# A change to a kernel

A Trainium2 kernel in Tile for eight cores. Each change is traced through the code before it is run; then its result is given, and at the end why.

## The inputs

The reference program's inputs, by name, type and shape, before any split over the cores:

~~~text
x: bfloat16 [4096, 512]
adj: bfloat16 [4096, 4096]
L0_gnn_W: bfloat16 [4, 128, 128]
L0_gnn_V: bfloat16 [4, 2, 128, 1]
L0_gnn_enc_bn_gamma: bfloat16 [512]
L0_gnn_enc_bn_beta: bfloat16 [512]
L0_gnn_enc_mlp_W: bfloat16 [512, 512]
L0_gnn_enc_mlp_b: bfloat16 [512]
L0_gnn_enc_mlp_bn_gamma: bfloat16 [512]
L0_gnn_enc_mlp_bn_beta: bfloat16 [512]
L0_gnn_dec_mlp_W: bfloat16 [512, 512]
L0_gnn_dec_mlp_b: bfloat16 [512]
L0_gnn_dec_mlp_bn_gamma: bfloat16 [512]
L0_gnn_dec_mlp_bn_beta: bfloat16 [512]
L1_gnn_W: bfloat16 [4, 512, 128]
L1_gnn_b: bfloat16 [4, 128]
L1_gnn_a_self: bfloat16 [4, 128]
L1_gnn_a_neigh: bfloat16 [4, 128]
~~~

## The kernel

This version passes the check below. Lines that stand in the diff are not repeated here, as marked.

~~~python
from concourse import mybir
import concourse.bass as bass
from concourse.masks import make_identity
from concourse.kernels.custom_comms.mesh import tile_mesh_allgather_device
F32 = mybir.dt.float32
BF = mybir.dt.bfloat16
I32 = mybir.dt.int32
ACT = mybir.ActivationFunctionType
OP = mybir.AluOpType
AX = mybir.AxisListType
GROUPS = [list(range(8))]
N = 4096
NO = 512
# ... lines 14 to 19 stand in the diff
    rows = (("core_a", "core_b", "hbm"), None)
    return {"x": rows, "adj": rows}
def kernel(tc, ins, outs):
    nc = tc.nc
    out = outs[0]
    import contextlib
    es = contextlib.ExitStack()
    with es:
        sb = es.enter_context(tc.sbuf_pool(name="sb", bufs=1))
        def T(shape, dt, off, name, bufs=1):
            return sb.tile(shape, dt, offset=off, name=name, bufs=bufs)
        m = MISC
        wmT = T([128, 4, 512], BF, m, "wmT")
        Wsb = T([128, 4, 128], BF, m + 4096, "Wsb")
        WT = T([128, 4, 128], BF, m + 5120, "WT")
        rden = T([128, 4, 512], BF, m + 6144, "rden")
        xc = T([128, 4, 512], F32, m + 10240, "xc")
        rhs = T([16, 4, 512], BF, m + 18432, "rhs")
        G = T([16, N], BF, m + 22528, "G")
        cur = [m + 40960]
        def S(shape, dt, name):
            n = 1
            for d in shape[1:]:
                n *= d
            nb = n * (2 if dt == BF else 4)
            t = T(shape, dt, cur[0], name)
            cur[0] += (nb + 31) // 32 * 32
            assert cur[0] <= END, name
# ... lines 48 to 53 stand in the diff
        st = S([128, 8], F32, "st")
        sg = S([128, 8, 8], F32, "sg")
        ac = S([128, 3, 8], F32, "ac")
        nt = S([128, 4, 4], F32, "nt")
        bst = S([128, 4, 6], F32, "bst")
        mv = S([128, 4, 2], F32, "mv")
        lnp = S([128, 2, 4], F32, "lnp")
        flg = S([128, 4], F32, "flg")
# ... lines 62 to 105 stand in the diff
                nc.vector.bn_stats(bst[:, t, :], src[:, t, :])
            for t in range(4):
                nc.vector.bn_aggr(mv[:, t, :], bst[:, t, :])
            rsqrt(lnp[:, 0, :], mv[:, :, 1], 4, 1e-5)
# ... lines 110 to 115 stand in the diff
            sums = nt[:, 0:2, :].rearrange("p a b -> p (a b)").rearrange("p (h k) -> p h k", k=2)
            bcoef = ac[:, k, :].rearrange("p (c h) -> p c h", c=2)
            mean, var = lnp[:, 0, :], lnp[:, 1, :]
# ... lines 119 to 125 stand in the diff
            nc.vector.tensor_tensor(bcoef[:, 1, :], gb[:, 2 * k + 1, :], m4[:], OP.subtract)
            return bcoef
        with tc.psum_pool(name="psA", bufs=1) as ps:
            def P(dt=F32, n=1536):
                return ps.tile([128, n], dt, name="s", tag="s", bufs=2)
            hbf = T([128, 4, 512], BF, W1 + 10240, "hbf")
            hT = T([128, 4, 512], BF, W1 + 14336, "hT")
            xw = T([128, 4, 512], BF, W1 + 18432, "xw")
# ... lines 134 to 204 stand in the diff
                nc.scalar.activation(p[:, 0:n], p[:, 0:n], ACT.Tanh, scale=0.5)
# ... lines 206 to 243 stand in the diff
                    nc.vector.memset(mx, 0.0)
                    for j0, j1 in JG:
                        p, n = scores(h, j0, j1)
                        nc.vector.tensor_scalar(p[:, 0:n], p[:, 0:n], 0.5, 0.5, OP.mult, OP.add)
                        for j in range(j0, j1):
                            q = p[:, (j - j0) * 512:(j - j0 + 1) * 512]
                            nc.vector.tensor_tensor(q, q, adjT[:, j, :], OP.mult)
                            nc.vector.tensor_tensor(mx, q, mx, OP.max)
                    nc.vector.tensor_copy(rden[:, h, :], mx)
                    pt = P(BF, 3072)
                    for t in range(4):
                        nc.tensor.transpose(pt[:, t * 128:(t + 1) * 128], rden[:, h, t * 128:(t + 1) * 128], ident[:])
                    nc.vector.tensor_reduce(m4[:], pt[:, 0:512].rearrange("p (t j) -> p t j", t=4), axis=AX.X, op=OP.max)
                    pm = P()
                    for t in range(4):
                        nc.vector.tensor_scalar(diag[:], ident[:], m4[:, t:t + 1], None, OP.mult)
                        nc.tensor.matmul(pm[:, t * 128:(t + 1) * 128], lhsT=ones[:], rhs=diag[:], start=True, stop=True)
                    nc.vector.tensor_copy(mx, pm[:, 0:512])
                    acc, den = accs()
                    for j0, j1 in JG:
                        p, n = scores(h, j0, j1)
                        nc.vector.tensor_scalar(p[:, 0:n], p[:, 0:n], 0.5, 0.5, OP.mult, OP.add)
                        for j in range(j0, j1):
                            q = p[:, (j - j0) * 512:(j - j0 + 1) * 512]
                            nc.vector.tensor_tensor(q, q, mx, OP.subtract)
                        wv2 = w[h][:, j0:j1, :].rearrange("p j i -> p (j i)")
                        av2 = adjT[:, j0:j1, :].rearrange("p j i -> p (j i)")
                        ev = p[:, 0:n] if h == 3 else wv2
                        nc.scalar.activation(ev, p[:, 0:n], ACT.Exp)
                        nc.vector.tensor_tensor(wv2, ev, av2, OP.mult)
                        accumulate(h, acc, den, j0, j1)
                    finish(h, acc, den)
        with tc.psum_pool(name="psB", bufs=1) as ps:
            def M():
                return ps.tile([128, 1024], F32, name="m", tag="m", bufs=2)
            def A():
                return ps.tile([128, 512], F32, name="a", tag="a", bufs=2)
            def Q(dt=F32, n=512):
                return ps.tile([128, n], dt, name="q", tag="q", bufs=2)
            def bn_local_T():
                for h in range(4):
                    nc.vector.bn_stats(bst[:, h, :], xc[:, h, :])
                for h in range(4):
                    nc.vector.bn_aggr(mv[:, h, :], bst[:, h, :])
                stv = st[:].rearrange("p (h k) -> p h k", k=2)
                nc.vector.tensor_copy(stv[:, :, 0], mv[:, :, 0])
                nc.vector.tensor_tensor(m4[:], mv[:, :, 0], mv[:, :, 0], OP.mult)
                nc.vector.tensor_tensor(stv[:, :, 1], mv[:, :, 1], m4[:], OP.add)
            bn_local_T()
            bm = S([1, 512], BF, "bm")
            nc.sync.dma_start(out=bm[:], in_=ins["L0_gnn_enc_mlp_b"][:].unsqueeze(0))
            c1 = batchnorm_coeffs(0)
            xnT = T([128, 4, 512], BF, MISC + 30720, "xnT")
# ... lines 297 to 303 stand in the diff
                    nc.tensor.matmul(z[:, 0:512], lhsT=ones[0:1, :], rhs=brow[:], start=False, stop=True)
                    for f in range(4):
                        nc.tensor.matmul(z[:, 512 + f * 128:640 + f * 128], lhsT=srcT[:, f, t * 128:(t + 1) * 128], rhs=ident[:], start=True, stop=True)
                    e = T([128, 512], BF, MISC + 34816, "e", bufs=2)
                    a = T([128, 512], F32, MISC + 36864, "a", bufs=2)
# ... lines 309 to 314 stand in the diff
                p = Q()
                for k, v in enumerate((src, sq)):
                    for h in range(4):
                        for t in range(4):
# ... lines 319 to 327 stand in the diff
            ycT = T([128, 4, 512], BF, MISC + 30720, "ycT")
# ... lines 329 to 335 stand in the diff
                yf = T([128, 512], F32, MISC + 14336, "yf", bufs=2)
                y = T([128, 512], BF, MISC + 22528, "y", bufs=2)
                nc.vector.tensor_tensor(yf[:], acc[:], rden[:, h, :], OP.mult)
                nc.vector.tensor_scalar(y[:], yf[:], c2[:, 0, h:h + 1], c2[:, 1, h:h + 1], OP.mult, OP.add)
                p2 = Q()
                nc.tensor.matmul(p2[:], lhsT=WT[:, h, :], rhs=y[:], start=True, stop=True)
                e = T([128, 512], BF, MISC + 34816, "e2", bufs=2)
                a = T([128, 512], F32, MISC + 36864, "a2", bufs=2)
                nc.scalar.activation(e[:], p2[:], ACT.Exp)
                nc.vector.tensor_scalar(a[:], p2[:], 0.0, -1.0, OP.max, OP.add)
                nc.vector.scalar_tensor_tensor(ycT[:, h, :], e[:], 1.0, a[:], OP.min, OP.add)
            wd = T([128, 4, 512], BF, W0, "wd")
            wdT = T([128, 4, 512], BF, W0 + 4096, "wdT")
            w1s = T([128, 4, 4, 128], BF, W0 + 8192, "w1s")
            w1rep = T([128, 4, 4, 128], BF, W0 + 12288, "w1rep")
            ab = T([128, 2, 4, 128], BF, W0 + 16384, "ab")
            pr = T([128, 4, 128], F32, W0 + 18432, "pr")
            w1a = T([128, 4, 8], BF, W0 + 20480, "w1a")
            w1af = T([128, 4, 8], F32, W0 + 20544, "w1af")
            bb = T([128, 512], BF, W0 + 20672, "bb")
            x = T([128, 4, 512], BF, W0 + 21696, "x")
            bd = T([1, 512], BF, W0 + 25792, "bd")
            nc.sync.dma_start(out=wd[:], in_=ins["L0_gnn_dec_mlp_W"][:, :].rearrange("(t p) f -> p t f", p=128))
            nc.scalar.dma_start(out=bd[:], in_=ins["L0_gnn_dec_mlp_b"][:].unsqueeze(0))
            nc.scalar.dma_start(out=w1s[:].rearrange("p t h o -> p h t o"), in_=ins["L1_gnn_W"][:, :, :].rearrange("h (t p) o -> p h t o", p=128)) if False else [
                nc.scalar.dma_start(out=w1s[:, :, h, :], in_=ins["L1_gnn_W"][h, :, :].rearrange("(t p) o -> p t o", p=128)) for h in range(4)]
            for k, nm in enumerate(["L1_gnn_a_self", "L1_gnn_a_neigh"]):
                nc.sync.dma_start(
                    out=ab[:, k, :, :],
                    in_=ins[nm][:, :].rearrange("h o -> (h o)").unsqueeze(0).to_broadcast([128, 512]).rearrange("p (h o) -> p h o", h=4))
            nc.sync.dma_start(out=bb[:], in_=ins["L1_gnn_b"][:, :].rearrange("h o -> (h o)").unsqueeze(0).to_broadcast([128, 512]))
            nc.sync.dma_start(out=x[:], in_=ins["x"][:, :].rearrange("(t p) f -> p t f", p=128))
            for f in range(4):
                pt = Q(BF, 1024)
                for t in range(4):
                    nc.tensor.transpose(pt[:, t * 128:(t + 1) * 128], wd[:, t, f * 128:(f + 1) * 128], ident[:])
                nc.vector.tensor_copy(wdT[:, f, :], pt[:, 0:512])
                for k in range(2):
                    nc.vector.tensor_tensor(pr[:], w1s[:, f, :, :], ab[:, k, :, :], OP.mult)
                    nc.vector.reduce_sum(w1af[:, f, 4 * k:4 * k + 4], pr[:], axis=AX.X)
# ... lines 376 to 387 stand in the diff
                p = Q()
                for h in range(4):
                    nc.vector.tensor_scalar(dg[:, k, h, :], ident[:], c3[:, k, h:h + 1], None, OP.mult)
                    nc.tensor.matmul(p[:, h * 128:(h + 1) * 128], lhsT=onesf[:], rhs=dg[:, k, h, :], start=True, stop=True)
                nc.vector.tensor_copy(acb[:, k, :], p[:])
            x2 = T([128, 4, 512], F32, W1 + 16896, "x2")
            for t in range(4):
                nc.vector.tensor_tensor(x2[:, t, :], h3[:, t, :], acb[:, 0, :], OP.mult)
                nc.vector.tensor_tensor(x2[:, t, :], x2[:, t, :], acb[:, 1, :], OP.add)
                nc.vector.tensor_tensor(x2[:, t, :], x2[:, t, :], x[:, t, :], OP.add)
            hb = T([128, 4, 512], BF, W1 + 25088, "hb")
            hT2 = T([128, 4, 512], BF, MISC + 30720, "hT2")
            layernorm(x2, hb)
            for f in range(4):
                pt = Q(BF, 1024)
                for t in range(4):
                    nc.tensor.transpose(pt[:, t * 128:(t + 1) * 128], hb[:, t, f * 128:(f + 1) * 128], ident[:])
# ... lines 405 to 415 stand in the diff
                for f in range(4):
                    nc.tensor.matmul(z[:, 512:520], lhsT=hT2[:, f, t * 128:(t + 1) * 128], rhs=w1a[:, f, :], start=f == 0, stop=f == 3)
                nc.vector.tensor_tensor(
                    pay[:, t, 0:520].rearrange("p (h c) -> p h c", h=4)[:, :, 0:128],
# ... lines 420 to 427 stand in the diff
                    nc.tensor.matmul(p[:], lhsT=w1rep[:, f, h, :], rhs=hT2[:, f, :], start=f == 0, stop=f == 3)
# ... lines 429 to 481 stand in the diff
                mb = T([128, 512], BF, W0 + 18432, "mb")
                def logits(h, j):
                    nc.scalar.activation(lg[:], esb[:, h, :], ACT.Prelu, bias=ee[:, j, 4 + h:5 + h], alpha=0.2)
                    nc.vector.tensor_scalar(am[:], adjT[:, j, :], -1.0, None, OP.add)
                    nc.vector.scalar_tensor_tensor(lg[:], am[:], 1e30, lg[:], OP.mult, OP.add)
                for h in range(4):
                    nc.vector.memset(mx[:], -3e38)
                    for j in range(32):
                        logits(h, j)
                        nc.vector.tensor_tensor(mx[:], mx[:], lg[:], OP.max)
                    nc.vector.tensor_copy(mb[:], mx[:])
                    pt = Q(BF, 1024)
                    for t in range(4):
                        nc.tensor.transpose(pt[:, t * 128:(t + 1) * 128], mb[:, t * 128:(t + 1) * 128], ident[:])
                    nc.vector.tensor_reduce(m4[:], pt[:, 0:512].rearrange("p (t j) -> p t j", t=4), axis=AX.X, op=OP.max)
                    pm = Q()
                    for t in range(4):
                        nc.vector.tensor_scalar(diag[:], ident[:], m4[:, t:t + 1], None, OP.mult)
                        nc.tensor.matmul(pm[:, t * 128:(t + 1) * 128], lhsT=ones[:], rhs=diag[:], start=True, stop=True)
                    nc.vector.tensor_copy(mx[:], pm[:])
                    acc = acc1()
                    for jg in range(8):
                        wt = wt1()
                        for jj in range(4):
                            logits(h, jg * 4 + jj)
# ... lines 507 to 518 stand in the diff
~~~

## The check

Each version is built for the chip and then run in the instruction-level simulator with its race detector on. The run must end, and the outputs must be finite and agree with the reference within bounds. A version can fail by a data race, a semaphore race, a deadlock, NaN or inf, wrong values, a read of memory that it has not written, or a refusal by the build. The simulator fills memory that was never written with NaN and refuses most reads of bytes that still belong to an earlier tile. Tile gives a tile its slot at its first write; tiles of one tag take their slots in the order in which the code first writes them, while other ready work may be reordered; a deadlock over slots is found when the kernel is built.

## Change 1, to the kernel above

~~~diff
--- before.py
+++ after.py
@@ -14,6 +14,8 @@
 H = 4
 SAFE_L0 = 60.0
 SAFE_L1 = 25.0
+KINDS = "DDADP"
+JT = [(k % 8) * 4 + k // 8 for k in range(32)]
 W0, W1, W2 = 0, 32768, 65536
 ADJ, VV, MISC, END = 98304, 131072, 165376, 212800
 def input_shard_spec():
@@ -48,6 +50,9 @@
             return t
         ident = S([128, 128], BF, "ident")
         ones = S([128, 128], BF, "ones")
+        onesf = S([128, 128], F32, "onesf")
+        rd4 = S([128, 4], F32, "rd4")
+        good = S([128, 1], F32, "good")
         wf = S([128, 64], BF, "wf")
         sel = S([16, 16], F32, "sel")
         gb = S([128, 6, 4], BF, "gb")
@@ -62,44 +67,46 @@
         flgi = S([1, 2], I32, "flgi")
         diag = S([128, 128], BF, "diag")
         m4 = S([128, 4], F32, "m4")
-        V = T([128, 8, 4, 512], BF, VV, "V")
+        V = [T([128, 8, 512], BF, VV + 8192 * t, "V%d" % t) for t in range(4)]
         adjT = T([128, 32, 512], BF, ADJ, "adjT")
         x = T([128, 4, 512], BF, W1, "x")
-        nc.sync.dma_start(out=x[:], in_=ins["x"][:, :].rearrange("(t p) f -> p t f", p=128))
+        xv = ins["x"][:, :].rearrange("(t p) f -> p t f", p=128)
+        for t in range(4):
+            (nc.sync, nc.scalar)[t % 2].dma_start(out=x[:, t, :], in_=xv[:, t, :])
         adjn = T([128, 4, N], BF, W2, "adjn")
         av = ins["adj"][:, :].rearrange("(t p) j -> p t j", p=128)
         vb = T([128, 4, 2, 128], BF, W1 + 4096, "vb")
         nc.scalar.dma_start(out=Wsb[:], in_=ins["L0_gnn_W"][:, :, :].rearrange("h d e -> d h e"))
-        nc.scalar.dma_start(
+        nc.sync.dma_start(
             out=vb[:],
             in_=ins["L0_gnn_V"][:, :, :, :].rearrange("h k d o -> (o h k d)").unsqueeze(0).to_broadcast([128, 1024]).rearrange("p (h k d) -> p h k d", h=4, k=2),
         )
         wm = T([128, 4, 512], BF, W1 + 6144, "wm")
-        nc.scalar.dma_start(out=wm[:], in_=ins["L0_gnn_enc_mlp_W"][:, :].rearrange("(t p) f -> p t f", p=128))
-        for c in range(4):
-            q = (nc.sync, nc.scalar)[c % 2]
-            q.dma_start(out=adjn[:, :, c * 1024:(c + 1) * 1024], in_=av[:, :, c * 1024:(c + 1) * 1024])
+        for t in range(4):
+            (nc.sync, nc.scalar)[t % 2].dma_start(out=adjn[:, t, :], in_=av[:, t, :])
+        nc.sync.dma_start(out=wm[:], in_=ins["L0_gnn_enc_mlp_W"][:, :].rearrange("(t p) f -> p t f", p=128))
+        make_identity(nc, ident[:])
         for k, nm in enumerate(["enc_bn", "enc_mlp_bn", "dec_mlp_bn"]):
             for q, g in enumerate(["gamma", "beta"]):
                 nc.gpsimd.dma_start(out=gb[:, 2 * k + q, :], in_=ins["L0_gnn_%s_%s" % (nm, g)][:].rearrange("(h p) -> p h", p=128))
-        make_identity(nc, ident[:])
         nc.vector.memset(ones[:], 1.0)
+        nc.vector.memset(onesf[:], 1.0)
+        nc.vector.memset(wf[:], 0.0)
         nc.vector.memset(G[:], 1.0)
-        nc.vector.memset(wf[:], 0.0)
         nc.vector.tensor_add(sel[:, 0:4], ident[0:16, 0:4], ident[0:16, 4:8])
         nc.vector.tensor_add(sel[:, 4:8], ident[0:16, 8:12], ident[0:16, 12:16])
         nc.vector.tensor_add(sel[:, 12:16], ident[0:16, 0:4], ident[0:16, 8:12])
         nc.vector.reduce_sum(sel[:, 8:9], sel[:, 12:16], axis=AX.X)
-        nc.vector.tensor_scalar(sel[:, 9:10], sel[:, 8:9], -1.0, 1.0, OP.mult, OP.add)
+        nc.vector.tensor_scalar(sel[:, 9:10], sel[:, 8:9], 1.0, -1.0, OP.mult, OP.add)
         def rsqrt(dst, src, w, eps):
             v, y, t = nt[:, 0, 0:w], nt[:, 1, 0:w], nt[:, 2, 0:w]
-            nc.vector.tensor_scalar(v, src, eps, None, OP.add)
+            nc.vector.tensor_scalar(v, src, 0.0, eps, OP.max, OP.add)
             nc.vector.tensor_scalar(t.bitcast(I32), v.bitcast(I32), 1, None, OP.logical_shift_right)
             nc.vector.tensor_scalar(y.bitcast(I32), t.bitcast(I32), -1.0, 1597463007.0, OP.mult, OP.add)
-            for it in range(4):
+            for it in range(3):
                 nc.vector.tensor_tensor(t, y, y, OP.mult)
                 nc.vector.scalar_tensor_tensor(t, t, -0.5, v, OP.mult, OP.mult)
-                o = dst if it == 3 else y
+                o = dst if it == 2 else y
                 nc.vector.scalar_tensor_tensor(o, t, 1.5, y, OP.add, OP.mult)
         def layernorm(src, dst):
             for t in range(4):
@@ -110,6 +117,14 @@
             nc.vector.scalar_tensor_tensor(lnp[:, 1, :], mv[:, :, 0], -1.0, lnp[:, 0, :], OP.mult, OP.mult)
             for t in range(4):
                 nc.scalar.activation(dst[:, t, :], src[:, t, :], ACT.Relu, bias=lnp[:, 1, t:t + 1], scale=lnp[:, 0, t:t + 1])
+        def gather_pieces(dst, make, src):
+            with tc.collective(replica_groups=GROUPS, shared_outs=[d[:] for d in dst], sems=4) as cc:
+                incs = []
+                for t in range(4):
+                    make(t)
+                    incs.append(cc.remote_dma_broadcast_einops(dst[t][:], src(t), remote_sem=cc.sems[t], repeat="R p f -> S p R f"))
+                for t in range(4):
+                    cc.wait_inc(cc.sems[t], incs[t], acquire=[dst[t][:]])
         def batchnorm_coeffs(k):
             tile_mesh_allgather_device(tc, sg[:], st[:], "R p f -> S p R f", replica_groups=GROUPS)
             nc.vector.reduce_sum(nt[:, 0:2, :].rearrange("p a b -> p (a b)"), sg[:].rearrange("p r k -> p k r"), axis=AX.X)
@@ -119,7 +134,6 @@
             nc.vector.tensor_scalar(mean, sums[:, :, 0], 0.125, None, OP.mult)
             nc.vector.tensor_tensor(m4[:], mean, mean, OP.mult)
             nc.vector.scalar_tensor_tensor(var, sums[:, :, 1], 0.125, m4[:], OP.mult, OP.subtract)
-            nc.vector.tensor_scalar(var, var, 0.0, None, OP.max)
             rsqrt(m4[:], var, 4, 1e-6)
             nc.vector.tensor_tensor(bcoef[:, 0, :], m4[:], gb[:, 2 * k, :], OP.mult)
             nc.vector.tensor_tensor(m4[:], mean, bcoef[:, 0, :], OP.mult)
@@ -134,71 +148,66 @@
             prod = T([128, 4, 128], F32, W1 + 22528, "prod")
             wv = T([128, 2, 4], F32, W1 + 24576, "wv")
             comb = T([16, 512], BF, W1 + 24640, "comb")
-            lo = T([16, 512], F32, W1 + 25664, "lo")
             hi = T([16, 512], BF, W1 + 27712, "hi")
+            layernorm(x, hbf)
             for k in range(2):
                 nc.vector.tensor_tensor(prod[:], Wsb[:], vb[:, :, k, :], OP.mult)
                 nc.vector.reduce_sum(wv[:, k, :], prod[:], axis=AX.X)
             for g, k in enumerate([1, 1, 0, 0]):
                 nc.vector.tensor_copy(wf[:, 4 * g:4 * g + 52:17], wv[:, k, :])
-            layernorm(x, hbf)
-            def transpose_rows(src, dst):
+            for t in range(4):
+                pt = P(BF, 3072)
                 for f in range(4):
-                    pt = P(BF, 3072)
-                    for t in range(4):
-                        nc.tensor.transpose(pt[:, t * 128:(t + 1) * 128], src[:, t, f * 128:(f + 1) * 128], ident[:])
-                    nc.vector.tensor_copy(dst[:, f, :], pt[:, 0:512])
-            transpose_rows(hbf, hT)
+                    nc.tensor.transpose(pt[:, f * 128:(f + 1) * 128], hbf[:, t, f * 128:(f + 1) * 128], ident[:])
+                nc.vector.tensor_copy(hT[:, :, t * 128:(t + 1) * 128], pt[:, 0:512].rearrange("p (f n) -> p f n", f=4))
             pf = P()
             for h in range(4):
                 nc.tensor.matmul(pf[0:16, 0:512], lhsT=wf[:, 16 * h:16 * h + 16], rhs=hT[:, h, :], start=h == 0, stop=h == 3)
             nc.vector.tensor_copy(hi[:], pf[0:16, 0:512])
-            nc.vector.tensor_tensor(lo[:], pf[0:16, 0:512], hi[:], OP.subtract)
-            nc.vector.tensor_scalar(lo[:], lo[:], sel[:, 9:10], None, OP.mult)
-            nc.vector.scalar_tensor_tensor(comb[:], hi[:], sel[:, 8:9], lo[:], OP.mult, OP.add)
+            nc.vector.scalar_tensor_tensor(comb[:], hi[:], sel[:, 9:10], pf[0:16, 0:512], OP.mult, OP.add)
             tile_mesh_allgather_device(tc, G[0:8, :].rearrange("p (r f) -> p r f", r=8), comb[0:8, :], "R p f -> S p R f", replica_groups=GROUPS)
             for h in range(4):
                 nc.vector.tensor_scalar(rhs[:, h, :], comb[:], sel[:, 4 + h:5 + h], sel[:, h:h + 1], OP.mult, OP.add)
-            for t in range(4):
+            def make_xw(t):
                 px = P()
                 for h in range(4):
                     nc.tensor.matmul(px[:, h * 128:(h + 1) * 128], lhsT=hT[:, h, t * 128:(t + 1) * 128], rhs=Wsb[:, h, :], start=True, stop=True)
                 nc.scalar.copy(xw[:, t, :], px[:, 0:512])
-            tile_mesh_allgather_device(
-                tc, V[:].rearrange("p r t f -> p r (t f)"), xw[:].rearrange("p t f -> p (t f)"), "R p f -> S p R f", replica_groups=GROUPS)
-            for g in range(6):
-                j0, j1 = g * 6, min(32, g * 6 + 6)
-                pt = P(BF, 3072)
-                for j in range(j0, j1):
-                    for t in range(4):
-                        nc.tensor.transpose(pt[:, (j - j0) * 512 + t * 128:(j - j0) * 512 + (t + 1) * 128], adjn[:, t, j * 128:(j + 1) * 128], ident[:])
-                nc.vector.tensor_copy(adjT[:, j0:j1, :].rearrange("p j i -> p (j i)"), pt[:, 0:(j1 - j0) * 512])
+            gather_pieces(V, make_xw, lambda t: xw[:, t, :])
             adjD = nc.dram_tensor("adjD", [128, 32, 512], BF)
-            nc.sync.dma_start(out=adjD[:, :, :], in_=adjT[:])
-            def transpose_w(src, dst):
-                for f in range(4):
-                    pt = P(BF, 3072)
-                    for t in range(4):
-                        nc.tensor.transpose(pt[:, t * 128:(t + 1) * 128], src[:, t, f * 128:(f + 1) * 128], ident[:])
-                    nc.vector.tensor_copy(dst[:, f, :], pt[:, 0:512])
-            transpose_w(wm, wmT)
-            pt = P(BF, 3072)
-            for h in range(4):
-                nc.tensor.transpose(pt[:, h * 128:(h + 1) * 128], Wsb[:, h, :], ident[:])
-            nc.vector.tensor_copy(WT[:].rearrange("p h d -> p (h d)"), pt[:, 0:512])
-            nc.vector.tensor_reduce(flg[0:16, 0:1], G[:], axis=AX.X, op=OP.max, apply_absolute_value=True)
-            nc.vector.tensor_reduce(flg[0:16, 1:2], comb[:], axis=AX.X, op=OP.max, apply_absolute_value=True)
-            nc.vector.tensor_tensor(flg[0:16, 0:1], flg[0:16, 0:1], flg[0:16, 1:2], OP.max)
-            nc.vector.tensor_scalar(diag[0:16, 0:1], flg[0:16, 0:1], SAFE_L0 / 2, None, OP.is_gt)
-            pfl = P()
-            nc.tensor.matmul(pfl[0:32, 0:1], lhsT=ones[0:16, 0:32], rhs=diag[0:16, 0:1], start=True, stop=True)
-            nc.vector.tensor_copy(flgi[0:1, 0:1], pfl[0:1, 0:1])
+            def bank(i, dt, n):
+                return ps.tile([128, n], dt, name=("acc", "den")[i % 2], tag=("acc", "den")[i % 2], bufs=1)
+            def flip_adj(i):
+                pt = bank(i, BF, 1024)
+                for k in range(2):
+                    j = JT[2 * i + k]
+                    for t in range(4):
+                        nc.tensor.transpose(pt[:, k * 512 + t * 128:k * 512 + (t + 1) * 128], adjn[:, t, j * 128:(j + 1) * 128], ident[:])
+                nc.vector.tensor_copy(adjT[:, 2 * i:2 * i + 2, :].rearrange("p j i -> p (j i)"), pt[:])
+            def flip_weights(i):
+                pt = bank(i, BF, 1024)
+                if i < 4:
+                    for t in range(4):
+                        nc.tensor.transpose(pt[:, t * 128:(t + 1) * 128], wm[:, t, i * 128:(i + 1) * 128], ident[:])
+                    nc.vector.tensor_copy(wmT[:, i, :], pt[:, 0:512])
+                else:
+                    for h in range(4):
+                        nc.tensor.transpose(pt[:, h * 128:(h + 1) * 128], Wsb[:, h, :], ident[:])
+                    nc.vector.tensor_copy(WT[:].rearrange("p h d -> p (h d)"), pt[:, 0:512])
+            def check_range():
+                nc.vector.tensor_reduce(flg[0:16, 0:1], G[:], axis=AX.X, op=OP.max, apply_absolute_value=True)
+                nc.vector.tensor_reduce(flg[0:16, 1:2], comb[:], axis=AX.X, op=OP.max, apply_absolute_value=True)
+                nc.vector.tensor_tensor(flg[0:16, 0:1], flg[0:16, 0:1], flg[0:16, 1:2], OP.max)
+                nc.vector.tensor_scalar(diag[0:16, 0:1], flg[0:16, 0:1], SAFE_L0 / 2, None, OP.is_gt)
+                pfl = ps.tile([128, 512], F32, name="den", tag="den", bufs=1)
+                nc.tensor.matmul(pfl[0:32, 0:1], lhsT=ones[0:16, 0:32], rhs=diag[0:16, 0:1], start=True, stop=True)
+                nc.vector.tensor_copy(flgi[0:1, 0:1], pfl[0:1, 0:1])
             w = [T([128, 32, 512], BF, o, "w%d" % k) for k, o in enumerate((W0, W1, W2))] + [adjT]
             JG = [(a, min(32, a + 3)) for a in range(0, 32, 3)]
             def raw(h, j0, j1):
                 p = P()
                 for j in range(j0, j1):
-                    nc.tensor.matmul(p[:, (j - j0) * 512:(j - j0 + 1) * 512], lhsT=G[:, j * 128:(j + 1) * 128], rhs=rhs[:, h, :], start=True, stop=True)
+                    nc.tensor.matmul(p[:, (j - j0) * 512:(j - j0 + 1) * 512], lhsT=G[:, JT[j] * 128:(JT[j] + 1) * 128], rhs=rhs[:, h, :], start=True, stop=True)
                 return p, (j1 - j0) * 512
             def scores(h, j0, j1):
                 p, n = raw(h, j0, j1)
@@ -206,38 +215,62 @@
                 return p, n
             def accumulate(h, acc, den, j0, j1):
                 for j in range(j0, j1):
-                    nc.tensor.matmul(acc[:], lhsT=V[:, j // 4, j % 4, h * 128:(h + 1) * 128], rhs=w[h][:, j, :], start=j == 0, stop=j == 31)
-                    nc.tensor.matmul(den[:], lhsT=ones[:], rhs=w[h][:, j, :], start=j == 0, stop=j == 31)
+                    nc.tensor.matmul(acc[:], lhsT=V[j // 8][:, j % 8, h * 128:(h + 1) * 128], rhs=w[h][:, j, :], start=j == 0, stop=j == 31)
+                    for t in range(4):
+                        nc.tensor.matmul(den[:, t:t + 1], lhsT=w[h][:, j, t * 128:(t + 1) * 128], rhs=ones[:, 0:1],
+                                         start=j == 0 and t == 0, stop=j == 31 and t == 3, skip_group_check=True)
             def finish(h, acc, den):
-                dn = T([128, 512], F32, MISC + 36864, "dn", bufs=2)
-                nc.vector.tensor_copy(dn[:], den[:])
-                nc.vector.tensor_copy(xc[:, h, :], acc[:])
-                nc.vector.reciprocal(dn[:], dn[:])
-                nc.vector.tensor_tensor(xc[:, h, :], xc[:, h, :], dn[:], OP.mult)
-                nc.vector.tensor_copy(rden[:, h, :], dn[:])
+                dn = T([128, 4, 128], F32, MISC + 36864, "dn")
+                rf = T([128, 512], F32, MISC + 38912, "rf")
+                nc.vector.reciprocal(rd4[:], den[:, 0:4])
+                nc.vector.tensor_tensor(dn[:], ident[:].unsqueeze(1).to_broadcast([128, 4, 128]), rd4[:].unsqueeze(2).to_broadcast([128, 4, 128]), OP.mult)
+                rb = ps.tile([128, 512], F32, name="den", tag="den", bufs=1)
+                nc.tensor.matmul(rb[:], lhsT=onesf[:], rhs=dn[:].rearrange("p t i -> p (t i)"), start=True, stop=True)
+                nc.vector.tensor_copy(rf[:], rb[:])
+                nc.vector.tensor_tensor(xc[:, h, :], acc[:], rf[:], OP.mult)
+                nc.vector.tensor_copy(rden[:, h, :], rf[:])
             def accs():
                 return (ps.tile([128, 512], F32, name="acc", tag="acc", bufs=1),
                         ps.tile([128, 512], F32, name="den", tag="den", bufs=1))
             GR = [(h, j0, j1) for h in range(4) for j0, j1 in JG]
+            flips = [lambda i=i: flip_adj(i) for i in range(16)] + [lambda i=i: flip_weights(i) for i in range(5)]
             with tc.manual_schedule(engines={mybir.EngineType.PE, mybir.EngineType.Activation}):
                 pend = [raw(*GR[0]), raw(*GR[1])]
+                todo = []
                 for k, (h, j0, j1) in enumerate(GR):
                     p, n = pend.pop(0)
+                    if k == 0:
+                        for _ in range(4):
+                            flips.pop(0)()
                     nc.scalar.activation(p[:, 0:n], p[:, 0:n], ACT.Tanh, scale=0.5)
                     wv2 = w[h][:, j0:j1, :].rearrange("p j i -> p (j i)")
                     av2 = adjT[:, j0:j1, :].rearrange("p j i -> p (j i)")
-                    ev = p[:, 0:n] if h == 3 else wv2
+                    ev = wv2
+                    if h == 3:
+                        et = T([128, 1536], BF, MISC + 30720, "et", bufs=2)
+                        ev = et[:, 0:n]
                     nc.scalar.activation(ev, p[:, 0:n], ACT.Exp, scale=0.5)
                     nc.vector.tensor_tensor(wv2, ev, av2, OP.mult)
                     if k + 2 < len(GR):
                         pend.append(raw(*GR[k + 2]))
-                    if j0 == 0:
-                        acc, den = accs()
-                    accumulate(h, acc, den, j0, j1)
-                    if j1 == 32:
-                        finish(h, acc, den)
+                    todo.append((h, j0, j1))
+                    if flips:
+                        for _ in range(min(len(flips), 4)):
+                            flips.pop(0)()
+                        if not flips:
+                            nc.sync.dma_start(out=adjD[:, :, :], in_=adjT[:])
+                            check_range()
+                        continue
+                    for _ in range(2 if k + 1 < len(GR) else 9):
+                        if todo:
+                            hh, a0, a1 = todo.pop(0)
+                            if a0 == 0:
+                                acc, den = accs()
+                            accumulate(hh, acc, den, a0, a1)
+                            if a1 == 32:
+                                finish(hh, acc, den)
             bad = nc.values_load(flgi[0:1, 0:1], min_val=0, max_val=128)
-            with tc.If(bad != 0):
+            with tc.If(bad != 0, preferred_fallthrough_block=False):
                 nc.sync.dma_start(out=adjT[:], in_=adjD[:, :, :])
                 for h in range(4):
                     mx = xc[:, h, :]
@@ -297,7 +330,7 @@
             for h in range(4):
                 nc.vector.tensor_scalar(xnT[:, h, :], xc[:, h, :], c1[:, 0, h:h + 1], c1[:, 1, h:h + 1], OP.mult, OP.add)
             def mlp(srcT, wT, brow, dst):
-                for t in range(4):
+                def tile(t):
                     z = M()
                     for f in range(4):
                         nc.tensor.matmul(z[:, 0:512], lhsT=srcT[:, f, t * 128:(t + 1) * 128], rhs=wT[:, f, :], start=f == 0, stop=False)
@@ -309,6 +342,7 @@
                     nc.scalar.activation(e[:], z[:, 0:512], ACT.Exp)
                     nc.vector.scalar_tensor_tensor(a[:], e[:], 1.0, z[:, 512:1024], OP.min, OP.add)
                     nc.vector.scalar_tensor_tensor(dst[:, t, :], z[:, 0:512], 0.0, a[:], OP.max, OP.add)
+                return tile
             def bn_local_N(src, sq):
                 for t in range(4):
                     nc.scalar.activation(sq[:, t, :], src[:, t, :], ACT.Square)
@@ -319,9 +353,7 @@
                             nc.tensor.matmul(p[:, 2 * h + k:2 * h + k + 1], lhsT=v[:, t, h * 128:(h + 1) * 128], rhs=ones[:, 0:1], start=t == 0, stop=t == 3)
                 nc.vector.tensor_scalar(st[:], p[:, 0:8], 1.0 / 512, None, OP.mult)
             h2 = T([128, 4, 512], BF, MISC + 18432, "h2")
-            mlp(xnT, wmT, bm, h2)
-            tile_mesh_allgather_device(
-                tc, V[:].rearrange("p r t f -> p r (t f)"), h2[:].rearrange("p t f -> p (t f)"), "R p f -> S p R f", replica_groups=GROUPS)
+            gather_pieces(V, mlp(xnT, wmT, bm, h2), lambda t: h2[:, t, :])
             sq = T([128, 4, 512], BF, MISC + 10240, "sq")
             bn_local_N(h2, sq)
             c2 = batchnorm_coeffs(1)
@@ -329,7 +361,7 @@
             for h in (3, 0, 1, 2):
                 acc = A()
                 for j in range(32):
-                    nc.tensor.matmul(acc[:], lhsT=V[:, j // 4, j % 4, h * 128:(h + 1) * 128], rhs=w[h][:, j, :], start=j == 0, stop=j == 31)
+                    nc.tensor.matmul(acc[:], lhsT=V[j // 8][:, j % 8, h * 128:(h + 1) * 128], rhs=w[h][:, j, :], start=j == 0, stop=j == 31)
                 if h == 3:
                     adjT = T([128, 32, 512], BF, ADJ, "adjT2")
                     nc.sync.dma_start(out=adjT[:], in_=adjD[:, :, :])
@@ -376,12 +408,12 @@
                 nc.vector.tensor_copy(w1rep[:, f, :, :], w1af[:, f, 0:4].unsqueeze(2).to_broadcast([128, 4, 128]))
             nc.vector.tensor_copy(w1a[:], w1af[:])
             h3 = T([128, 4, 512], BF, W1, "h3")
-            mlp(ycT, wdT, bd, h3)
+            mlp3 = mlp(ycT, wdT, bd, h3)
+            for t in range(4):
+                mlp3(t)
             sq3 = T([128, 4, 512], BF, W1 + 4096, "sq3")
             bn_local_N(h3, sq3)
             c3 = batchnorm_coeffs(2)
-            onesf = T([128, 128], F32, W1 + 8192, "onesf")
-            nc.vector.memset(onesf[:], 1.0)
             dg = T([128, 2, 4, 128], F32, W1 + 8704, "dg")
             acb = T([128, 2, 512], F32, W1 + 12800, "acb")
             for k in range(2):
@@ -405,11 +437,11 @@
                 nc.vector.tensor_copy(hT2[:, f, :], pt[:, 0:512])
             PW = 536
             pay = T([128, 4, PW], BF, W2, "pay")
-            V1 = T([128, 8, 4, PW], BF, VV, "V1")
+            V1 = [T([128, 8, PW], BF, VV + t * 8 * PW * 2, "V1%d" % t) for t in range(4)]
             r = T([128, 4, 512], BF, W2 + 8192, "r")
             esb = T([128, 4, 512], F32, W2 + 12288, "esb")
             nc.vector.memset(pay[:], 1.0)
-            for t in range(4):
+            def make_pay(t):
                 z = M()
                 for f in range(4):
                     nc.tensor.matmul(z[:, 0:512], lhsT=hT2[:, f, t * 128:(t + 1) * 128], rhs=w1s[:, f, :, :].rearrange("p h o -> p (h o)"), start=f == 0, stop=f == 3)
@@ -420,8 +452,7 @@
                     z[:, 0:512].rearrange("p (h c) -> p h c", h=4), bb[:].rearrange("p (h c) -> p h c", h=4), OP.add)
                 nc.vector.tensor_copy(pay[:, t, 520:528], z[:, 512:520])
                 nc.vector.tensor_tensor(pay[:, t, 528:536], z[:, 512:520], pay[:, t, 520:528], OP.subtract)
-            tile_mesh_allgather_device(
-                tc, V1[:].rearrange("p r t f -> p r (t f)"), pay[:].rearrange("p t f -> p (t f)"), "R p f -> S p R f", replica_groups=GROUPS)
+            gather_pieces(V1, make_pay, lambda t: pay[:, t, :])
             for h in range(4):
                 p = Q()
                 for f in range(4):
@@ -429,53 +460,70 @@
                 nc.scalar.activation(r[:, h, :], p[:], ACT.Exp, scale=-0.8)
                 nc.scalar.copy(esb[:, h, :], p[:])
                 nc.vector.tensor_scalar(r[:, h, :], r[:, h, :], 1e20, None, OP.min)
-            Vj = V1[:].rearrange("p r t f -> p (r t) f")
             ee = T([128, 32, 8], F32, W2 + 20480, "ee")
             cl = T([128, 32, 4], F32, W2 + 21504, "cl")
+            ncl = T([128, 32, 4], F32, W2 + 23040, "ncl")
             Bj = T([128, 32, 4], F32, W2 + 22016, "Bj")
             Dj = T([128, 32, 4], F32, W2 + 22528, "Dj")
-            nc.vector.tensor_tensor(ee[:], Vj[:, :, 520:528], Vj[:, :, 528:536], OP.add)
-            nc.vector.tensor_reduce(flg[:, 2:3], ee[:].rearrange("p j k -> p (j k)"), axis=AX.X, op=OP.max, apply_absolute_value=True)
-            nc.vector.tensor_scalar(diag[:, 0:1], flg[:, 2:3], SAFE_L1, None, OP.is_gt)
-            pfl = Q()
-            nc.tensor.matmul(pfl[:, 0:1], lhsT=ones[:], rhs=diag[:, 0:1], start=True, stop=True)
-            nc.vector.tensor_copy(flgi[0:1, 1:2], pfl[0:1, 0:1])
-            nc.vector.tensor_scalar(cl[:], ee[:, :, 4:8], 30.0, -30.0, OP.min, OP.max)
-            nc.scalar.activation(Bj[:], cl[:], ACT.Exp)
-            nc.scalar.activation(Dj[:], cl[:], ACT.Exp, scale=0.2)
-            ob = T([128, 4, 512], BF, W1, "ob")
+            for t in range(4):
+                k = slice(8 * t, 8 * t + 8)
+                nc.vector.tensor_tensor(ee[:, k, :], V1[t][:, :, 520:528], V1[t][:, :, 528:536], OP.add)
+                nc.vector.tensor_scalar(cl[:, k, :], ee[:, k, 4:8], 30.0, -30.0, OP.min, OP.max)
+                nc.vector.tensor_scalar(ncl[:, k, :], cl[:, k, :], -1.0, None, OP.mult)
+                nc.scalar.activation(Bj[:, k, :], cl[:, k, :], ACT.Exp)
+                nc.scalar.activation(Dj[:, k, :], cl[:, k, :], ACT.Exp, scale=0.2)
+            def check_range1():
+                nc.vector.tensor_reduce(flg[:, 2:3], ee[:].rearrange("p j k -> p (j k)"), axis=AX.X, op=OP.max, apply_absolute_value=True)
+                nc.vector.tensor_scalar(diag[:, 0:1], flg[:, 2:3], SAFE_L1, None, OP.is_gt)
+                pfl = Q()
+                nc.tensor.matmul(pfl[:, 0:1], lhsT=ones[:], rhs=diag[:, 0:1], start=True, stop=True)
+                nc.vector.tensor_copy(flgi[0:1, 1:2], pfl[0:1, 0:1])
+                nc.vector.tensor_scalar(good[:], pfl[:, 0:1], 0.0, None, OP.is_equal)
+            ob = T([128, 4, 4, 128], BF, W1, "ob")
             def accumulate1(acc, wt, h, jg):
                 for jj in range(4):
                     j = jg * 4 + jj
                     for t in range(4):
                         nc.tensor.matmul(
-                            acc[:, t // 2, t % 2, 0:129], lhsT=wt[:, jj, t * 128:(t + 1) * 128], rhs=Vj[:, j, h * 130:h * 130 + 129],
+                            acc[:, t // 2, t % 2, 0:129], lhsT=wt[:, jj, t * 128:(t + 1) * 128], rhs=V1[j // 8][:, j % 8, h * 130:h * 130 + 129],
                             start=j == 0 and t % 2 == 0, stop=j == 31 and t % 2 == 1, skip_group_check=True)
-            def finish1(h, acc):
+            def finish1(h, acc, slow=False):
                 o = T([128, 4, 128], F32, W1 + 4096, "of", bufs=2)
                 q = T([128, 4], F32, W1 + 8192, "rd", bufs=2)
+                hs = slice(h * 128, (h + 1) * 128)
                 for t in range(4):
                     nc.vector.reciprocal(q[:, t:t + 1], acc[:, t // 2, t % 2, 128:129])
+                if not slow:
+                    nc.vector.tensor_scalar(q[:], q[:], good[:], None, OP.mult)
                 for t in range(4):
                     nc.scalar.activation(o[:, t, :], acc[:, t // 2, t % 2, 0:128], ACT.Relu, scale=q[:, t:t + 1])
-                nc.gpsimd.tensor_tensor(ob[:, :, h * 128:(h + 1) * 128], o[:], x2[:, :, h * 128:(h + 1) * 128], OP.add)
+                nc.gpsimd.tensor_tensor(x2[:, :, hs] if slow else ob[:, h, :, :], o[:], x2[:, :, hs], OP.add)
             def acc1():
                 return ps.tile([128, 2, 2, 256], F32, name="m", tag="m", bufs=2)
             def wt1():
                 return T([128, 4, 512], BF, W0, "wt", bufs=3)
-            for h in range(4):
+            def fast(h):
                 acc = acc1()
                 for jg in range(8):
                     wt = wt1()
+                    kind = KINDS[(h * 8 + jg) % len(KINDS)]
                     for jj in range(4):
                         j = jg * 4 + jj
-                        nc.vector.tensor_scalar(wt[:, jj, :], r[:, h, :], Dj[:, j, h:h + 1], Bj[:, j, h:h + 1], OP.mult, OP.max)
+                        if kind == "A":
+                            qq = T([128, 512], F32, W2 + 24576, "qq", bufs=2)
+                            nc.scalar.activation(qq[:], esb[:, h, :], ACT.Relu, scale=-1.0, bias=ncl[:, j, h:h + 1])
+                            nc.scalar.activation(wt[:, jj, :], qq[:], ACT.Exp, scale=0.8, bias=cl[:, j, h:h + 1])
+                        else:
+                            eng = nc.vector if kind == "D" else nc.gpsimd
+                            eng.tensor_scalar(wt[:, jj, :], r[:, h, :], Dj[:, j, h:h + 1], Bj[:, j, h:h + 1], OP.mult, OP.max)
                     wt2 = wt[:].rearrange("p j i -> p (j i)")
                     nc.vector.tensor_tensor(wt2, wt2, adjT[:, jg * 4:jg * 4 + 4, :].rearrange("p j i -> p (j i)"), OP.mult)
                     accumulate1(acc, wt, h, jg)
-                finish1(h, acc)
+                return acc
+            acc = fast(0)
+            check_range1()
             bad1 = nc.values_load(flgi[0:1, 1:2], min_val=0, max_val=128)
-            with tc.If(bad1 != 0):
+            with tc.If(bad1 != 0, preferred_fallthrough_block=False):
                 lg = T([128, 512], F32, W0 + 12288, "lg")
                 am = T([128, 512], F32, W0 + 14336, "am")
                 mx = T([128, 512], F32, W0 + 16384, "mx1")
@@ -507,12 +555,20 @@
                             nc.vector.tensor_tensor(lg[:], lg[:], mx[:], OP.subtract)
                             nc.scalar.activation(wt[:, jj, :], lg[:], ACT.Exp)
                         accumulate1(acc, wt, h, jg)
+                    finish1(h, acc, slow=True)
+            og = [T([128, 8, 512], BF, W1 + 9216 + 8192 * k, "og%d" % k, bufs=1) for k in range(2)] + [T([128, 8, 512], BF, W0 + 12288 + 8192 * k, "og%d" % (2 + k)) for k in range(2)]
+            ov = out[:, :].rearrange("(r t p) f -> p (r t) f", r=8, t=4)
+            with tc.collective(replica_groups=GROUPS, shared_outs=[o[:] for o in og], sems=4) as cc:
+                incs = []
+                for h in range(4):
+                    if h:
+                        acc = fast(h)
                     finish1(h, acc)
-            og = T([128, 8, 4, 512], BF, VV, "og")
-            tile_mesh_allgather_device(
-                tc, og[:].rearrange("p r t f -> p r (t f)"), ob[:].rearrange("p t f -> p (t f)"), "R p f -> S p R f", replica_groups=GROUPS)
-            ov = out[:, :].rearrange("(r t p) f -> p (r t) f", r=8, t=4)
-            ogv = og[:].rearrange("p r t f -> p (r t) f")
-            for c in range(4):
-                q = (nc.sync, nc.scalar)[c % 2]
-                q.dma_start(out=ov[:, c * 8:(c + 1) * 8, :], in_=ogv[:, c * 8:(c + 1) * 8, :])
+                    incs.append(cc.remote_dma_broadcast_einops(og[h][:], ob[:, h, :, :].rearrange("p t f -> p (t f)"), remote_sem=cc.sems[h], repeat="R p f -> S p R f"))
+                for h in range(4):
+                    cc.wait_inc(cc.sems[h], incs[h], acquire=[og[h][:]])
+            for h in range(4):
+                for c in range(2):
+                    (nc.sync, nc.scalar)[c].dma_start(
+                        out=ov[:, c * 16:(c + 1) * 16, h * 128:(h + 1) * 128],
+                        in_=og[h][:].rearrange("p r (t f) -> p (r t) f", t=4)[:, c * 16:(c + 1) * 16, :])
~~~

### Trace

1. The hunks, in order.
- Constants: KINDS, and the block order JT.
- Small tiles onesf, rd4, good.
- V becomes four tiles [128,8,512]. x and adjn are loaded in other pieces. sel[:,9] flips sign. rsqrt gets a clamp and three rounds.
- New gather_pieces (a collective, four semaphores). The variance clamp leaves batchnorm_coeffs.
- Layer 0: `lo` goes, hT is filled per t, the adjacency flips move into the score loop on the PSUM tags acc and den, den becomes four columns, and finish uses rd4/dn/rb/rf. For h=3, `et` holds the exps. A `todo` list delays accumulation.
- mlp returns a per-t function, and h2 is gathered in pieces.
- Layer 1: V1 as four tiles, ncl, three engines for wt, check_range1 after head 0, `good`, a slow path that writes x2, and the output gathered per head into og0..og3.

2. Small-tile space, from MISC+40960 to END, is 6464 bytes. The tiles, rounded to 32: ident 256, ones 256, onesf 512, rd4 32, good 32, wf 128, sel 64, gb 64, st 32, sg 256, ac 96, nt 64, bst 96, mv 32, lnp 32, flg 32, flgi 32, diag 256, m4 32. They sum to 2304, and bm adds 1024, giving 3328. It fits.

3. Does the permutation agree everywhere? JT[0]=0, JT[1]=4, JT[8]=1, JT[31]=7·4+3=31. Position j=8t+r holds global block 4r+t. raw uses `G[:, JT[j] * 128:...]`, flip_adj transposes block JT[2i+k] into adjT slot 2i+k, and V[j//8][:, j%8] is piece t from rank r, which is block 4r+t. adjD keeps this order for adjT2, and ee is filled by 8t..8t+7 from V1[t]. All agree.

4. comb: sel 9 is s8−1. With s8=1, comb=pf, rounded to bf16. With s8=0, comb=pf−hi. These are the old hi and lo. Only pf is in PSUM, so one PSUM input. rsqrt clamps its source with `0.0, eps, OP.max, OP.add`, which covers the removed line, and the third round (it==2) writes dst.

5. Score loop by hand. PSUM: tag s has 2 × 3 banks, acc 1 and den 1, eight in all. A bank() tile of 1024 bf16 is 2 KiB. raw(0) and raw(1) fill both s slots. At k=0 four flips run (acc, den, acc, den), each freed by its Vector copy, which needs only the transposes. exp(0) frees s for raw(2). Flips finished: 8 after k=0, then 12, 16, 20, and all 21 at k=4. The product at k=0 reads adjT 0..2, filled by flips 0 and 1. At k=4 it reads 12..14, filled by flips 6 and 7. Every read follows its writer.

6. todo holds 5 entries after k=4. k=5 gives 6→4, then 3, 2, 1, and 0 at k=9. Head 0 ends at k=10, so finish(0) comes before head 1's accs(). The last trip, k=43, empties the list. w[1] is first written at k=11, over wm, hT, xw and comb, whose readers were issued by k=4. w[2] lies over adjn, also finished. For h=3 the product overwrites adjT after the adjD store at k=4, which is a tracked dependency.

7. den accumulation: `start=j == 0 and t == 0`. The Trainium skill's PSUM page says the first flag clears the bits of the whole 2 KiB bank in the written quadrants. M=128 covers all four, so columns 1..3 at j=0 find clear bits and overwrite, and later matmuls add. Only columns 0..3 are read, by `nc.vector.reciprocal(rd4[:], den[:, 0:4])`. That read frees den, so rb can take the slot. rb = onesf.T·dn, both fp32 with N=512, puts 1/den[i] in column i of every partition. xc then takes acc (PSUM) and rf (SBUF).

8. Space at MISC+30720: et takes 2×3072 and ends at 36864, dn 2048 ends at 38912, rf 2048 ends at 40960, where the small tiles begin. xnT, e and a come later at these offsets.

9. Layer 1 arithmetic. D and P kinds: max(exp(−0.8p)·exp(0.2c), exp(c)). A kind: exp(0.8·relu(−p−c)+c), the same value. GpSimd reads r, Dj, Bj and writes wt, all SBUF. Space in W2: Dj ends at 23040, ncl at 23552, and qq runs 24576..28672. No overlap.

10. The first `acc` lives across the If, holding one of two m slots. Does the slow branch then starve? Its four heads can use the other slot in turn, each freed by `finish1(h, acc, slow=True)`, since a slot comes from the free ones. `good` is 0 on that branch, so the fast result adds Relu(0) to an x2 that already holds the slow result. On the normal branch good is 1.

11. Output buffers. og0 is W1+9216..17408 and og1 is W1+17408..25600. x2 is 4·512·4 = 8192 bytes at W1+16896..25088. Both og tiles overlap x2, which finish1 still reads for h=0..3 inside the collective: `x2[:, :, hs]`. Is this a stale read or a cycle? A tile gets its bytes at first write, only once x2 is released, and x2 is released after its last accessor, finish1(3). So no peer should write og early if the collective announces shared_outs only once they are held.

12. Does finish1(3) wait on og? It needs acc (m slots freed by earlier finishes), `of`, rd, ob and x2. ob is W1..4096, `of` ends at 8192, and rd lies below 9216. fast(h) needs wt at W0..12288, r, esb and adjT, and none touches og2/og3 at W0+12288..28672. No printed line makes finish1 read og, and the sends only read ob[:, h], a separate slice per head. The og claim and the sends can be deferred past finish1(3). The cost is lost overlap. A hang needs the collective's entry or a send to be placed ahead of the GpSimd adds. The body of tc.collective is not printed, so this risk stays open.

13. og2 and og3 cover w1rep, ab, pr, x and the slow path's lg, am, mx1, mb, all last used earlier. V1 tiles are 8576 bytes each and end at 165376 = MISC. Four semaphores serve four pieces, each waited with its own inc. Output: og[h] viewed as [128,32,128] matches ov's columns for head h.

14. Weighing. Values, PSUM groups, permutation and space close. The riskiest new access is og0/og1 over the live x2. The rule that og takes its bytes only after x2's last read, with no printed dependency of finish1 on og, closes it. The remaining doubt is a deadlock at that collective. The forecast is a pass, with that as the main alternative.

Verdict before the run: it passes the check (chance of passing: 60 in 100).

### Result

The version read memory that it had not written, or went out of bounds.

~~~text
concourse.bass_interp.WorkerFailure: Worker process crashed during simulation: 1 (exit code 1), 2 (exit code 1), 3 (exit code 1), 4 (exit code 1), 5 (exit code 1), 6 (exit code 1), 7 (exit code 1), 8 (exit code 1)
Worker 1 raised RuntimeError: Attempt to read data for psum tensor m_5736 (id: 245) accessed memory that's potentially conflicting with
- m_4010 (line 502, id: 232)
(The other workers' errors are in this exception's `raised`, and on stderr.)
~~~

## Trying a fix

The message says that a read of m_5736 touched bytes still belonging to m_4010, allocated at line 502, the `ps.tile` of `acc1`. `acc = fast(0)` binds head 0's accumulator, likely m_4010. The slow branch then rebinds the same Python name at its own `acc = acc1()`. Building traces that branch whatever the flag, so after the join `finish1(h, acc)` with h=0 gets slow head 3's tile, likely m_5736. With the arm skipped, that tile was never written. Nothing reads head 0's tile, so its slot was free for reuse. The line that sets this off is `acc = fast(0)`, with the `if h:` that relies on it. The repair must keep head 0's tile under a name the arm does not rebind. No other printed name is read across an arm that rebinds it.

~~~diff
--- before.py
+++ after.py
@@ -521,5 +521,5 @@
                     accumulate1(acc, wt, h, jg)
                 return acc
-            acc = fast(0)
+            acc0 = fast(0)
             check_range1()
             bad1 = nc.values_load(flgi[0:1, 1:2], min_val=0, max_val=128)
@@ -562,6 +562,5 @@
                 incs = []
                 for h in range(4):
-                    if h:
-                        acc = fast(h)
+                    acc = fast(h) if h else acc0
                     finish1(h, acc)
                     incs.append(cc.remote_dma_broadcast_einops(og[h][:], ob[:, h, :, :].rearrange("p t f -> p (t f)"), remote_sem=cc.sems[h], repeat="R p f -> S p R f"))
~~~

Head 0's finish now reads the tile its own matmuls wrote, whichever way the branch goes. That tile really holds one of two m slots across the arm; the four slow heads take the other in turn, each freed by its finish. No bytes are added. The failure may have hidden a second fault: og0 and og1 lie over x2 inside the output collective, and a claim placed badly could deadlock. Their claim can follow finish1(3), so a pass is more likely. Chance of passing: 80 in 100.

The patched version deadlocked.

~~~text
concourse.bass_interp.DeadlockException: Deadlock detected!
Tile qq_6159 (needed by I-6160, InstActivation from kernel.py::514) is waiting for a slot of tag 'offset=90112 bytes=2048 bufs=2 align_bytes=32' of pool 'sb' (bufs=2); all of that tag's slots are held by qq_6153, qq_6156.
Tile m_4374 (needed by I-4223, BassTileConditionalBlock from kernel.py::526) is waiting for a slot of tag 'm' (without tag= or offset=, a tile's tag is its name) of pool 'psB' (bufs=2); only 1 of that tag's slots is held (by m_4010), but this control-flow block can't start until as many are free as its body uses.
If the tiles on a line above must be live at the same time, raise bufs= for their tag or give some of them another tag.
If tiles on the same bytes must be live at the same time, give one of them other bytes, for example with offset= or a larger ring window.
[cut]
~~~

### A second try, on top of the first

The first fault is gone; the build now stops on a second one that it hid. The cause held, but the patch fell short: it kept m_4010, head 0's accumulator, live across the If. Tag m has two slots. The conditional block needs as many free as its body uses, here two, so one free slot does not let m_4374 in; m_4010 is released only by `finish1(0, ...)` behind that block. The qq_6159 line is likely a consequence in a later fast head. The message is cut. PSUM is full: m takes four banks, a and q two each. So head 0 must be finished before the If. `finish1` then writes ob[:, 0] early, and slow head 0 must overwrite ob[:, 0] rather than add into x2, which is no longer read for that head.

~~~diff
--- before.py
+++ after.py
@@ -498,5 +498,5 @@
                 for t in range(4):
                     nc.scalar.activation(o[:, t, :], acc[:, t // 2, t % 2, 0:128], ACT.Relu, scale=q[:, t:t + 1])
-                nc.gpsimd.tensor_tensor(x2[:, :, hs] if slow else ob[:, h, :, :], o[:], x2[:, :, hs], OP.add)
+                nc.gpsimd.tensor_tensor(x2[:, :, hs] if slow and h else ob[:, h, :, :], o[:], x2[:, :, hs], OP.add)
             def acc1():
                 return ps.tile([128, 2, 2, 256], F32, name="m", tag="m", bufs=2)
@@ -523,4 +523,5 @@
             acc0 = fast(0)
             check_range1()
+            finish1(0, acc0)
             bad1 = nc.values_load(flgi[0:1, 1:2], min_val=0, max_val=128)
             with tc.If(bad1 != 0, preferred_fallthrough_block=False):
@@ -562,6 +563,7 @@
                 incs = []
                 for h in range(4):
-                    acc = fast(h) if h else acc0
-                    finish1(h, acc)
+                    if h:
+                        acc = fast(h)
+                        finish1(h, acc)
                     incs.append(cc.remote_dma_broadcast_einops(og[h][:], ob[:, h, :, :].rearrange("p t f -> p (t f)"), remote_sem=cc.sems[h], repeat="R p f -> S p R f"))
                 for h in range(4):
~~~

Both m slots can be free before the If, since finish1(0) releases head 0's tile and depends on nothing in the arm. With the arm skipped ob[:, 0] holds the fast result; with it taken slow head 0 replaces that with its own sum over an unchanged x2, while heads 1 to 3 work as before. No bytes or slots are added. What remains is a claim of og0 or og1 over live x2, or a fault in the cut text; both look less likely than a pass. Chance of passing: 82 in 100.

The patched version passed the check.

The pass confirms the order: head 0 finished before the If and a conditional block that finds enough free m slots. The patch cures both faults; the patched version was not run on a chip. The second try's "a second one that it hid" is false: change 1 was built and reached the simulator, and the slot deadlock was made by the first try, which kept head 0's tile live across the If. That build stopped before any simulated read, so it is this pass that shows the first fault gone. The first try's "must keep head 0's tile under a name the arm does not rebind" is too strict as well: with head 0 finished before the If, the name `acc` would also do. The skipped arm was exercised, while slow head 0's new write to ob[:, 0] is not proven. "must be finished before the If" is too strong, since its sums could be copied to SBUF. "no longer read for that head" holds only behind the If: slow head 0 still adds `x2[:, :, hs]`. Nothing of the change is given up.

## Why change 1 failed

A tile read should be of bytes that this tile wrote; the stated check refuses most others. Before the change each `finish1(h, acc)` followed its own `acc = acc1()` in the same trip. The second fault's rule comes from its message: this conditional block, which does not use the held m_4010, starts only with as many slots of tag `m` free as its body uses.

Chip harm of the first fault is unclear: slot and layout match, so the fast sums may be read by accident, but nothing printed guarantees it.

The trace in hindsight. Step 10 went wrong: "The first `acc` lives across the If, holding one of two m slots." It took the name `acc` to mean the same tile throughout, and did not follow that name through the arm to `finish1(h, acc)` at h=0. The tile of `fast(0)` is in fact released after its last matmul. Its claim that four slow heads can use "the other slot in turn" fails too: once the first try really kept the tile live, the block could not start with one slot free. Step 14's "Values, PSUM groups, permutation and space close" therefore fails as to values.

Step 14 ranked the og0/og1 overlap with `x2` as the riskiest access and feared a deadlock at the collective. The patched version leaves that overlap as it was and passed, so no deadlock appeared there. The one that did appear lay over the m slots, at the If. The recounts in steps 2, 5, 6 and 13 hold.

To carry over. When a tile made before a Tile If is used after it, check whether the arm's traced Python reassigns that name, and test the later read with the arm skipped. Then count slots: a tile held across the If that the arm does not itself use must leave as many slots of its tag free as the whole arm uses, even if the arm's tiles could take one slot in turn.
